# A change to a kernel

A Trainium2 kernel in raw Bass. Each change is traced through the code before it is run; then its result is given, and at the end why.

## The inputs

From the reference program:

~~~python
kernel_name = 'mk_cond_seq_d2_seqx_r2_331cf4'
~~~

The reference program's inputs, by name, type and shape:

~~~text
x: float32 [4, 1024, 512]
cond_1024: float32 [4, 512]
L0_cond_ln_g: float32 [512]
L0_cond_ln_b: float32 [512]
L0_cond_Wg: float32 [512, 512]
L0_cond_bg: float32 [512]
L0_cond_Wb: float32 [512, 512]
L0_cond_bb: float32 [512]
L0_cond_Wqkv: float32 [1536, 512]
L0_cond_bqkv: float32 [1536]
L0_cond_Wp: float32 [512, 512]
L0_cond_bp: float32 [512]
L0_cond_W1: float32 [2048, 512]
L0_cond_b1: float32 [2048]
L0_cond_W2: float32 [512, 2048]
L0_cond_b2: float32 [512]
L1_cond_g1: float32 [512]
L1_cond_w_ada1: float32 [1024, 512]
L1_cond_b_ada1: float32 [1024]
L1_cond_w_qkv: float32 [1536, 512]
L1_cond_b_qkv: float32 [1536]
L1_cond_w_proj: float32 [512, 512]
L1_cond_b_proj: float32 [512]
L1_cond_g2: float32 [512]
L1_cond_w_ada2: float32 [1024, 512]
L1_cond_b_ada2: float32 [1024]
L1_cond_w_fc1: float32 [2048, 512]
L1_cond_b_fc1: float32 [2048]
L1_cond_w_fc2: float32 [512, 2048]
L1_cond_b_fc2: float32 [512]
~~~

## The kernel

This version passes the check below. Parts that the changes do not touch are left out, as marked.

~~~python
from contextlib import ExitStack
from itertools import islice
import concourse.bass as bass
from concourse import mybir
FP32, BF16, F32R = mybir.dt.float32, mybir.dt.bfloat16, mybir.dt.float32r
ALU = mybir.AluOpType
ACT = mybir.ActivationFunctionType
AX = mybir.AxisListType
P = 128
B, T, D = 4, 1024, 512
H, HD = 16, 32
FF = 2048
TT = T // P
# ... lines 14 to 32 left out
PIECES = [[(W_AT[name], a, c, *SHAPES[name]) for name in names for _, k, n in [TERNARY[W_AT[name]]]
# ... lines 34 to 36 left out
ROW = {name: sum(n for _, n in VECTORS[:i]) for i, (name, _) in enumerate(VECTORS)}
ROWS = sum(n for _, n in VECTORS)
# ... lines 39 to 77 left out
class Attention:
# ... lines 79 to 102 left out
    def __init__(self, nc, ctx, sems, name, scale, out_scale, ident, stage, staged, values, tok, ps, prior=None, apart=False):
# ... lines 104 to 115 left out
        if prior:
            self.q, self.k, self.p, self.vx, self.sum_at, self.sum = prior.q, prior.k, prior.p, prior.vx, prior.sum_at, prior.sum
# ... lines 118 to 141 left out
    def buffers(self, nc, sb):
# ... lines 143 to 147 left out
        self.sum = sb("sum", [P, self.NS, HALF], FP32)
# ... lines 149 to 207 left out
    def run_sp(self, sp, b, late, after, extra=None, ready=None):
# ... lines 209 to 233 left out
    def pool_sums(self, M, j):
        pairs, n = divmod(M, H // 2)
        return 4 * self.PER_HALF * M - len(self.DVE_SUMS) * pairs + j + 1 - sum(self.by_dve(M, i) for i in range(j + 1))
    def dve_sums(self, M, j):
        return len(self.DVE_SUMS) * (M // (H // 2)) + sum(self.by_dve(M, i) for i in range(j + 1))
    def sum_tiles(self, eng, M, j):
# ... lines 240 to 242 left out
        return self.sum[:, self.SUM_AT[j], :], [self.key_tile(u, kt) for kt in range(3 * r, min(3 * r + 3, TT))]
# ... lines 244 to 305 left out
    def values_round(self, pe, E, r):
# ... lines 307 to 316 left out
        for c, (half, kt) in enumerate(self.VALUES[r]):
            rounds = [n for n in range(self.ROUNDS) if self.VALUES[n][c][0] == half]
            at = [j for j in used if j // self.PER_HALF == half]
            tile, weights = ((self.sum[:, self.SUM_AT[at[0]], :], self.ones[:, :]) if kt == self.SUM else
# ... lines 321 to 452 left out
def layer0(nc, ins, mod, x_in, x_out, ss1, ident, ps):
    ctx, sems = ExitStack(), Semaphores(nc)
    with ctx:
# ... lines 456 to 461 left out
        def kept(name, shape, other, wanted):
            at = -(-nc.sbuf_base // 32) * 32
            return keep.enter_context(nc.sbuf_tensor(name, shape, FP32)), nc.alloc_sbuf_tensor_at("a_" + other, wanted, F32R, offset=at)
        Pending.xv, h_lo = kept("xv", [P, TT, D], "h_lo", [P, TT, KC, P])
        Pending.tok, h_hi = kept("tok", [P, TT, D], "h_hi", [P, KC, T])
        xv, tok, h_lo, h_hi = Pending.xv[:, :, :], Pending.tok[:, :, :], h_lo[:, :, :, :], h_hi[:, :, :]
        Pending.stage_at = nc.sbuf_base
        stage = Pending.stage = [keep.enter_context(nc.sbuf_tensor(n, [P, KC, T], F32R)) for n in ("qh", "ql", "kh", "kl")]
        s_hi, s_lo = sem("hi"), sem("lo")
        att = Pending.att = Attention(nc, keep, sems, "a_", 1.0, float(D) ** -0.5, ident, stage, (s_hi, s_lo), xv, tok, ps)
        Pending.own_at = -(-nc.sbuf_base // 32) * 32
        w, w_lo = shared("w", [P, KC, 3 * D], "w_lo", [P, KC, 3 * D])
        next_w = Pending.w = nc.alloc_sbuf_tensor_at("a_next_w", [P, KC, 3 * D], BF16, offset=Pending.own_at)
        next_wp = Pending.wp = nc.alloc_sbuf_tensor_at("a_next_wp", [P, KC, D], BF16, offset=Pending.own_at + 6 * KC * D)
        bqk = sb("bqk", [P, 2 * KC], FP32)
        bv = sb("bv", [P, D], FP32)
        mod_p = sb("mod_p", [P, 2 * B * KC], FP32)
        mod_e = sb("mod_e", [P, 4 * B * KC], FP32)
        mod_t = sb("mod_t", [4 * B * KC, P], FP32)
        cT = sb("cT", [P, KC, B], FP32)
        cqT = sb("cqT", [P, KC, B], BF16)
        cam = sb("cam", [B, 1 + B], FP32)
        cs = sb("cs", [P, 6, B], FP32)
        vT = sb("vT", [P, ROWS], FP32)
        emb = sb("emb", [P, 2, 2 * KC, B], FP32)
        unit = sb("all_one", [P, P], FP32)
        r1 = sb("r1", [P, 2, TT], FP32)
        am1 = sb("am1", [P, 5, TT], FP32)
        dq_t = mod_t[0:TT, :]
        part = sb("part", [P, len(PIECES), max(len(g) for g in PIECES)], FP32)
        inv = sb("inv", [P, len(TERNARY)], FP32)
        late = [t[:, :, :].bitcast(FP32).rearrange("p k t -> p (k t)") for t in stage]
        wp = late[0][:, 0:KC * D].rearrange("p (k n) -> p k n", k=KC)
        mod_r = late[0][:, KC * D:(KC + 2) * D].rearrange("p (i d) -> p i d", i=2)
        bp = late[0][:, (KC + 2) * D:(KC + 3) * D]
        oT = late[1].rearrange("p (k t) -> p k t", k=KC)
        h1 = late[2].rearrange("p (t d) -> p t d", t=TT)
        xn = late[3].rearrange("p (t d) -> p t d", t=TT)
        wgb = late[0].rearrange("p (i k n) -> p i k n", i=2, k=KC)
        c4 = late[1][0:B, 0:D]
        vrow = late[1][0:ROWS, D:D + P]
        gb_rows = late[1][0:B, 2 * D:4 * D].rearrange("b (i d) -> b i d", i=2)
        st = sb("st", [P, TT, 6], FP32)
        mv = [sb(f"mv{i}", [P, TT, 2], FP32) for i in range(2)]
        sd = [sb(f"sd{i}", [P, TT], FP32) for i in range(2)]
        rs = [sb(f"rs{i}", [P, TT], FP32) for i in range(2)]
        nm = sb("nm", [P, TT], FP32)
        nmx = sb("nmx", [P, TT], FP32)
        st1 = sb("st1", [P, TT, 6], FP32)
        s_w, s_late = sem("w_in"), sem("late_in")
        s_x, s_res = sem("x_in"), sem("res_in")
        s_store = sem("store")
        s_vf, s_vt = sem("v_front"), sem("v_tail")
        s_var, s_sd = sem("var"), sem("sd_ok")
        s_z = sem("z")
        s_tr, s_trA, s_trF, s_trG, s_trD = sem("tr"), sem("trA"), sem("trF"), sem("trG"), sem("trD")
        s_nm = sem("nm")
        s_ghi, s_glo, s_ones = sem("w_hi"), sem("w_lo"), sem("ones")
        s_gin, s_gout = [sem(f"w_hi_in{g}") for g in range(5)], [sem(f"w_hi_out{g}") for g in range(5)]
        s_qk, s_next = sem("qk"), sem("next_in")
        s_vp, s_val = sem("vp"), sem("val")
        s_op, s_opA, s_opD = sem("op"), sem("opA"), sem("opD")
        s_y, s_xb, s_h1 = sem("y"), sem("xb"), sem("h1")
        s_var1, s_sd1, s_zt, s_hb, s_x1, s_ss = (sem(n) for n in ("var1", "sd1_ok", "zt", "hb", "x1", "ss_ok"))
        s_x0, s_ct, s_gbc, s_gbt = (sem(n) for n in ("x_in_half", "cT_in", "gb_rows", "gb_t"))
        s_small, s_wg, s_wb, s_unit, s_cd, s_cb, s_vt_ps = (sem(n) for n in ("small", "wg_in", "wb_in", "unit_ok", "cd", "cb", "vec_t"))
        s_gb, s_mod0, s_mt0, s_rows0, s_pro = (sem(n) for n in ("gb", "mod0", "mod0_t", "rows0", "v_pro"))
        s_mout, s_wl, s_wsum, s_tot, s_inv, s_wr = (sem(n) for n in ("mout", "wl", "wsum", "tot", "inv_ok", "wr"))
        s_vw, s_clip, s_tern, s_wout = (sem(n) for n in ("v_weights", "clip", "tern", "wout"))
        s_emb, s_ve, s_mode, s_mte, s_rowse = (sem(n) for n in ("emb", "v_emb", "mod_e", "mod_e_t", "rows_e"))
        s_g1_in, s_sd2, s_v1, s_n1, s_n2 = (sem(n) for n in ("g1_in", "sd2", "v_next", "n1", "n2"))
        s_sc1, s_rnd1, s_q1, s_dq, s_qout = (sem(n) for n in ("sc1", "rnd1", "q1", "dq", "q1_out"))
        s_dqt, s_dqrow = sem("dq_t_ps"), sem("dq_row_ok")
        s_gm, s_nmx = sem("gamma"), sem("nmx")
        s_rr, s_xr, s_vl = sem("root_inv"), sem("x_rooted"), sem("v_last")
        UN = 2 * KC
# ... lines 538 to 545 stand in the diff
        TOKENS_AT = {(14, 4): 0, (14, 5): 1, (14, 7): 2, (15, 0): 3, (15, 1): 4, (15, 3): 5}
        COPIED_AT = {(14, 5): 0, (14, 6): 1, (15, 0): 2, (15, 1): 3, (15, 2): 4, (15, 4): 5}
        PART_AT = {(15, 4): ((0, 0),), (15, 5): ((0, 1),), (15, 7): ((0, 2),), (16, 0): ((1, 0),), (16, 1): ((1, 1),),
                   (16, 2): ((1, 2),), (16, 6): ((2, 0),)}
        mods, wq, dws = Pending.mods, Pending.wq, Pending.dws
        pflat = att.p[:, :, :].rearrange("p a n -> p (a n)")
        junk = att.ots[:, :, :].rearrange("p u n -> p (u n)").bitcast(BF16)
        piece = lambda b, j: pflat[:, PIECE * j:PIECE * (j + 1)] if b == 0 else pflat[:, 2 * PIECE + j % 2 * PIECE:2 * PIECE + (j % 2 + 1) * PIECE]
        done = lambda b: sum(len(g) for g in PIECES[:b])
        tensors = lambda b: sum(len(s) for s in STREAMS[:b])
        ORDER = lambda b: (0, 1, 2, 3) if b == 0 else (2, 3, 0, 1)
        def ternary(b, j):
            n = ORDER(b).index(j)
            return junk if n == 0 or b and n == 2 else piece(b, ORDER(b)[n - 1]).bitcast(BF16)[:, 0:PIECE]
        LOADS = lambda b: 16 * (6 * b - 2 if b else 0)
        xs = pflat[:, 0:TT * D].rearrange("p (t d) -> p t d", t=TT)
        buf = lambda b: xs if b < B - 1 else xv
        g1 = att.sum[:, 2:4, :]
        bits = lambda b: [att.vx[1][:, :, :].rearrange("p t d -> p (t d)").bitcast(BF16)] + [buf(b)[:, t, 0:D // 2].bitcast(BF16) for t in range(TT - 1)]
        sums = nc.alloc_sbuf_tensor_at("a_w_hi", [P, 2 * T], F32R, offset=att.sum_at)
        HOMES = [att.q[3][:, :], att.k[3][:, :], sums[:, 0:T], sums[:, T:2 * T]]
        group = lambda g: HOMES[g].rearrange("p (k s c) -> p k s c", k=KC, s=2)
        value_hi = lambda i: HOMES[i].rearrange("p (k n) -> p k n", k=2)
        cut = lambda t, g: t[:, :, 0:2 * D].rearrange("p k (s q c) -> p k s q c", s=2, q=KC)[:, :, :, g, :]
        SD_AT, NORM_AT, LARGEST_AT, SCALE_AT, BITS_AT, DQT_AT, DQROW_AT = 2, 3, 7, 15, 16, 16, 18
        dq_ps = ps[0:TT, 7, P:2 * P]
        OUTS = 16 * (TT + 2)
        SUM_AT = ((4, 5, 6, 7), (None, None, 3, 4), (None, None, 3, 4), (None, None, 3, 4))
        ROUND_AT = ((10, 11, 12, 13),) + ((8, 9, 17, 18),) * 3
        TERN_AT = ((11, 12, 13, 14),) + ((10, 12, 19, 21),) * 3
        TOT_AT, INV_AT = (8, 6, 6, 6), (9, 6, 6, 6)
        EMB_AT, MODE_AT, MTE_AT, ROWSE_AT = 15, 16, 17, 18
        total = lambda i: ps[:, 7, 448 + i:449 + i]
        emb_ps = ps[:, 7, 0:4 * B * KC].rearrange("p (i c b) -> p i c b", i=2, b=B)
        mode_ps = ps[0:4 * B * KC, 7, P:2 * P]
        vec_ps = ps[:, 7, 2 * P:2 * P + ROWS]
        gb_row_ps = ps[0:B, 5:7, :]
        gb_ps = ps[:, 4, P:P + 2 * KC * B].rearrange("p (i c b) -> p i c b", i=2, b=B)
        cam_ps = ps[:, 7, P:P + B]
        mod0_ps = ps[0:2 * B * KC, 7, 0:P]
        across = lambda name, n=KC, at=0: vT[:, ROW[name] + at:ROW[name] + at + n].rearrange("p (c a) -> p c a", a=1).broadcast_to([P, n, B])
        along = lambda i, n: cs[:, i, :].rearrange("p (a b) -> p a b", a=1).broadcast_to([P, n, B])
        table = lambda t, i: t.rearrange("p (b i k) -> p i k b", b=B, i=2)[:, i, :, :]
        mod_col = lambda b, i, k: mod_p[:, 2 * KC * b + KC * i + k:2 * KC * b + KC * i + k + 1]
        UNITS = [(m, c) for q in range(KC) for c in range(2) for m in (q, KC + q)]
        BANKS = (0, 1, 2, 6)
        bank = lambda b, v: Y_BANK[v] if b and v < 4 else ((1, 2, 6, 0) if b else BANKS)[v % 4]
        PRE = 8
        MT = 20
        HALVES = [(c, k) for c in range(2) for k in range(KC)]
        def batches(eng, front, batch):
            front(0)
            for b in range(B):
                batch(b, b == B - 1)
        with nc.Block() as block:
            @block.sync
            def _(sp):
                def front(b):
                    sp.dma_start(xn, x_in[bass.ds(b * T, T), :].rearrange("(t p) d -> p t d", p=P)).then_inc(s_x, 16)
                def weights(b, some):
                    for j in some:
                        i, a, c, k, n = PIECES[b][j]
                        sp.dma_start(piece(b, j).rearrange("p (k n) -> p k n", k=k),
                                     ins["w_" + TERNARY[i][0]][a * P:(a + k) * P, c:c + n].rearrange("(k p) n -> p k n", p=P)).then_inc(s_wl, 16)
                def store_hi(g):
                    for i in range(2) if g == KC else (g,):
                        sp.wait_ge(s_ghi, (KC if g == KC else 0) + i + 1)
                        sp.dma_start(Pending.w_hi[:, (KC if g == KC else 0) + i, :], HOMES[i].bitcast(FP32)).then_inc(s_gout[g], 16)
                def load_hi(g):
                    for i in range(2) if g == KC else (g,):
                        sp.wait_ge(s_gout[g], 32 if g == KC else 16)
                        sp.dma_start(HOMES[i].bitcast(FP32), Pending.w_hi[:, (KC if g == KC else 0) + i, :]).then_inc(s_gin[g], 16)
                def first(b):
                    for lo, landed in ((0, s_x0), (4, s_x)):
                        sp.dma_start(xn[:, lo:lo + 4, :], x_in[lo * P:(lo + 4) * P, :].rearrange("(t p) d -> p t d", p=P)).then_inc(landed, 16)
                    sp.dma_start(cT[:, :, :], ins["cT"].rearrange("(k p) b -> p k b", p=P)).then_inc(s_ct, 16)
# ... lines 622 to 632 left out
                def quantized(b):
                    if b < B - 1:
                        sp.wait_ge(s_wout, 16 * (2 + done(b + 1) - done(1) + 2))
# ... lines 636 to 643 left out
                def batch(b, last):
# ... lines 645 to 653 left out
                    def after():
                        if last:
                            sp.wait_ge(s_wout, 16 * (2 + done(2) - done(1)))
# ... lines 657 to 689 left out
                    if not last:
                        sp.wait_ge(s_wsum, done(b + 1) + 2)
# ... lines 692 to 703 left out
            def _(pool):
# ... lines 705 to 712 left out
                def batch(b, last):
                    if b:
                        shift(b - 1)
                    for n, j in enumerate(ORDER(b)) if b else ():
                        i, a, c, k, cols = PIECES[b][j]
                        pool.wait_ge(s_tern, done(b) + n + 1)
# ... lines 719 to 753 left out
                pool.wait_ge(s_wout, 16 * (2 + done(B) - done(1)))
            @block.tensor
            def _(pe):
# ... lines 757 to 826 left out
                def batch(b, last):
# ... lines 828 to 832 left out
                    for v in range(2 * UN + TT):
# ... lines 834 to 863 left out
                        if v == TOT_AT[b]:
                            for j, (i, _, _, _, _) in enumerate(PIECES[b]):
                                pe.wait_ge(s_wsum, done(b) + j + 1)
# ... lines 867 to 911 left out
            def _(act):
# ... lines 913 to 915 left out
                def modulate(b, some):
                    for n in some:
                        c, k = HALVES[n]
                        to, at = h_hi[:, k, c * HALF:(c + 1) * HALF], ps[:, FRONT_BANK(b)[n], :]
                        if n in EXACT(b):
                            act.wait_ge(s_trG, exacts(b, n) + 1)
                            act.activation(to, at, ACT.Copy).then_inc(s_trA, 1)
                            continue
                        act.wait_ge(s_tr, UN * b + n + 1)
                        act.activation(to, at, ACT.Identity,
                                       bias=mod_col(b, 1, k), scale=mod_col(b, 0, k)).then_inc(s_trA, 1)
                        act.activation(at, at, ACT.Identity,
                                       bias=mod_col(b, 1, k), scale=mod_col(b, 0, k)).then_inc(s_trF, 1)
# ... lines 929 to 931 left out
                        return
                    act.wait_ge(s_qk, 8)
                    for i in range(2):
                        act.wait_ge(s_gout[i], 16)
                        act.activation(value_hi(i), w[:, 2 * i:2 * i + 2, 2 * D:3 * D], ACT.Copy).then_inc(s_ghi, 1)
                def absolute(b, j):
                    act.wait_ge(s_wl, LOADS(b) + 16 * (4 if b == 0 else 2 if j < 2 else 4))
                    act.wait_ge(s_wsum, done(b) + j)
                    act.activation(junk, piece(b, j), ACT.Abs, accum_out=part[:, b, j:j + 1]).then_inc(s_wsum, 1)
                def square(b, t):
                    act.wait_ge(s_x1, TT * b + t + 1 + 1)
                    act.wait_ge(s_ss, TT * b + t + 1)
                    act.activation(att.ots[:, t % 2, :], xs[:, t, :], ACT.Square, accum_out=ss1[:, bass.ds(TT * b + t, 1)]).then_inc(s_ss, 1)
                def root(b):
                    act.wait_ge(s_ss, TT * (b + 1) + 1)
                    act.activation(r1[:, 0, :], ss1[:, TT * b:TT * (b + 1)], ACT.Sqrt, bias=RMS_EPS, scale=1.0 / D).then_inc(s_sd2, 1)
                def first(b):
                    roots(0)
                    act.wait_ge(s_w, 16 * 3)
                    split(0)
                    act.wait_ge(s_mod0, 1)
                    modulate(0, range(UN))
                    att.credits_act(act)
                def rounded(b, t):
                    act.activation(buf(b)[:, t, :], buf(b)[:, t, :], ACT.Identity, bias=MAGIC, scale=am1[:, 3, t:t + 1]).then_inc(s_rnd1, 1)
                def batch(b, last):
                    def unit_work(v):
                        if v in SUM_AT[b]:
                            if b:
                                act.wait_ge(s_ss, TT * b + 1)
                            absolute(b, SUM_AT[b].index(v))
                        if v in ROUND_AT[b]:
                            n = ROUND_AT[b].index(v)
                            j = ORDER(b)[n]
                            i = PIECES[b][j][0]
                            act.wait_ge(s_inv, tensors(b + 1))
                            if b and n >= 2:
                                act.wait_ge(s_wl, LOADS(b) + 16 * 6)
                            act.activation(piece(b, j), piece(b, j), ACT.Identity, bias=MAGIC, scale=inv[:, i:i + 1]).then_inc(s_wr, 1)
                        if b and SCALE_AT <= v < SCALE_AT + TT // 2:
                            act.wait_ge(s_sc1, b)
                            for t in (2 * (v - SCALE_AT), 2 * (v - SCALE_AT) + 1):
                                rounded(b - 1, t)
                    for v, (m, c) in enumerate(UNITS):
                        act.wait_ge(s_qk, 2 * UN * b + v + 1)
                        if b and v in (1, 5):
                            act.wait_ge(s_x1, TT * b + 1 - (TT - 2 if v == 1 else 0))
                        hi = stage[0] if m < KC else stage[2]
                        act.activation(hi[:, m % KC, c * HALF:(c + 1) * HALF], ps[:, bank(b, v), :], ACT.Identity,
                                       bias=bqk[:, m:m + 1]).then_inc(s_hi, 1)
                        if b == 0 and v % 4 == 1:
                            split(v // 4 + 1)
                        if b and v == 0:
                            square(b - 1, TT - 3)
                            square(b - 1, TT - 2)
                        if b and v == 1:
                            square(b - 1, TT - 1)
                            root(b - 1)
                        unit_work(v)
                    for v in range(2 * UN, 2 * UN + TT):
                        unit_work(v)
                    att.m_row(act, H * b, 0, 1)
                    act.wait_ge(s_emb, 1)
                    act.wait_ge(s_qout, OUTS * b)
                    att.warm(act, b)
                    def normalize(t):
                        act.wait_ge(s_nmx, b + 1)
                        act.activation(xn[:, t, :], xn[:, t, :], ACT.Identity, bias=nmx[:, t:t + 1], scale=rs[0][:, t:t + 1]).then_inc(s_z, 1)
                    att.run_act(act, b, upper=lambda: act.wait_ge(s_wout, 16 * (2 + done(b + 1) - done(1))))
                    if not last:
                        roots(b + 1)
                    for i in range(EARLY, len(TOKENS)):
                        k, c = TOKENS[i]
                        act.wait_ge(s_op, len(TOKENS) * b + i + 1)
                        act.activation(oT[:, k, c * HALF:(c + 1) * HALF], ps[:, T_BANK[i], :], ACT.Copy).then_inc(s_opA, 1)
                    for t in range(TT + 5 if last else TT + 1):
# ... lines 1008 to 1013 stand in the diff
                        if t < TT:
                            act.wait_ge(s_var1, TT * b + t + 1)
                            act.activation(sd[1][:, t:t + 1], mv[1][:, t, 1:2], ACT.Sqrt, bias=LN_EPS).then_inc(s_sd1, 1)
                        if 3 <= t < (TT + 3 if last else TT):
                            if not last:
                                act.wait_ge(s_wsum, done(b + 1) + (t - 2) // 2)
                            square(b, t - 3)
                            if last:
                                act.wait_ge(s_ss, TT * b + t - 2 + 1)
                                act.activation(r1[:, 0, t - 3:t - 2], ss1[:, TT * b + t - 3:TT * b + t - 2], ACT.Sqrt, bias=RMS_EPS, scale=1.0 / D).then_inc(s_sd2, 1)
# ... lines 1024 to 1036 stand in the diff
                        act.wait_ge(s_sc1, b + 1)
                        for t in range(TT):
                            rounded(b, t)
                act.sem_inc(s_ss, 1)
                batches(act, first, batch)
                act.wait_ge(s_ss, TT * B + 1)
            @block.vector
            def _(dve):
                FRONT, TAIL = TT + 1 + TT - 1 + 1, 3 * TT
                def stats(ch, t):
                    ch.mark(dve.bn_stats(st[:, t, :], xn[:, t, :]))
                def aggregate(ch):
                    ch.wait_alone()
                    for t in range(TT):
                        ins_ = dve.bn_aggr(mv[0][:, t, :], st[:, t, :])
                        if t < TT - 1:
                            ch.mark(ins_)
                    ins_.then_inc(s_var, 1)
                def normalize(ch, b):
                    dve.wait_ge(s_sd, b + 1)
                    dve.wait_ge(s_var, b + 1)
                    ch.mark(dve.reciprocal(rs[0][:, :], sd[0][:, :]))
                    ch.wait()
                    for t in range(TT):
                        dve.tensor_scalar(xn[:, t, :], xn[:, t, :], mv[0][:, t, 0:1], rs[0][:, t:t + 1],
                                          ALU.subtract, ALU.mult).then_inc(s_z, 1)
                    ch.close()
                def exact(b, n):
                    k, at = HALVES[n][1], ps[:, FRONT_BANK(b)[n], :]
                    dve.wait_ge(s_tr, UN * b + n + 1)
                    dve.tensor_scalar(at, at, mod_col(b, 0, k), mod_col(b, 1, k), ALU.mult, ALU.add).then_inc(s_trG, 1)
                def rest(b, n):
                    c, k = HALVES[n]
                    dve.wait_ge(s_trA, UN * b + n + 1)
                    if n not in EXACT(b):
                        dve.wait_ge(s_trF, UN * b + n + 1 - exacts(b, n))
                    dve.tensor_tensor(h_lo[:, 4 * c:4 * c + 4, k, :], ps[:, FRONT_BANK(b)[n], :].rearrange("p (t c) -> p t c", c=P),
                                      h_hi[:, k, c * HALF:(c + 1) * HALF].rearrange("p (t c) -> p t c", c=P),
                                      ALU.subtract).then_inc(s_trD, 1)
                def modulate(b, half):
                    for k in range(KC):
                        if half == 0:
                            exact(b, KC + k)
                        rest(b, KC * half + k)
                def split(g):
                    if g < KC:
                        dve.wait_ge(s_ghi, g + 1)
                        dve.tensor_tensor(cut(w_lo, g), cut(w, g), group(g), ALU.subtract).then_inc(s_glo, 1)
                        return
                    for i in range(2):
                        dve.wait_ge(s_ghi, KC + i + 1)
                        dve.tensor_tensor(w_lo[:, 2 * i:2 * i + 2, 2 * D:3 * D], w[:, 2 * i:2 * i + 2, 2 * D:3 * D], value_hi(i),
                                          ALU.subtract).then_inc(s_glo, 1)
                def vectors(ch):
                    for i in range(2):
                        dve.wait_ge(s_gb, i + 1)
                        dve.tensor_copy(gb_rows[:, i, :], gb_row_ps[:, i, :]).then_inc(s_gbc, 1)
                    dve.wait_ge(s_small, 16 * (1 + len(VECTORS)))
                    ch.mark(dve.tensor_reduce(cam[:, 0:1], c4, AX.X, ALU.max, apply_absolute_value=True))
                    ch.wait()
                    dve.tensor_scalar(cam[:, 1:1 + B], ident[0:B, 0:B], cam[:, 0:1], None, ALU.mult).then_inc(s_cd, 1)
                    dve.wait_ge(s_vt_ps, 1)
                    ch.mark(dve.tensor_copy(vT[:, :], vec_ps))
                def rows0():
                    dve.wait_ge(s_mt0, 1)
                    dve.tensor_copy(mod_t[0:2 * B * KC, :], mod0_ps).then_inc(s_rows0, 1)
                def conditions(ch):
                    dve.wait_ge(s_cb, 1)
                    ch.mark(dve.tensor_scalar(cs[:, 0, :], cam_ps, Q_EPS, None, ALU.max))
                def condition_bits(ch):
                    ch.wait()
                    ch.mark(dve.reciprocal(cs[:, 1, :], cs[:, 0, :]))
                    ch.mark(dve.tensor_scalar(cs[:, 3, :], cs[:, 0, :], 1.0 / 127.0, None, ALU.mult))
                    ch.wait()
                    ch.mark(dve.tensor_scalar(cs[:, 2, :], cs[:, 1, :], 127.0, None, ALU.mult))
                    ch.wait()
                    ch.mark(dve.tensor_tensor(emb[:, 0, 0:KC, :], cT[:, :, :], along(2, KC), ALU.mult))
# ... lines 1114 to 1178 left out
                def first(b):
# ... lines 1180 to 1196 left out
                    modulate(0, 0)
                    modulate(0, 1)
                    condition_bits(chp)
                def batch(b, last):
                    for v in range(2 * UN + TT):
# ... lines 1202 to 1221 left out
                                                           Q_EPS, ALU.mult, ALU.max))
                                chw.wait()
                                dve.reciprocal(inv[:, i:i + 1], dws[:, i:i + 1]).then_inc(s_inv, 1)
                        if b:
                            if v == SD_AT:
                                chn = Chain(dve, s_v1, NEXT * (b - 1), NEXT)
                                inverse_roots(chn, b - 1)
                                dve.wait_ge(s_store, 16 * TT * b + 16)
                            if NORM_AT <= v < NORM_AT + TT // 2:
                                for t in (2 * (v - NORM_AT), 2 * (v - NORM_AT) + 1):
                                    modulated(b - 1, t)
                            if LARGEST_AT <= v < LARGEST_AT + TT:
                                largest(chn, b - 1, v - LARGEST_AT)
                            if v == SCALE_AT:
                                scales(chn, b - 1)
                                chn.close()
                            if BITS_AT <= v < BITS_AT + TT // 2:
                                for t in (2 * (v - BITS_AT), 2 * (v - BITS_AT) + 1):
                                    eight_bits(b - 1, t)
                            if v == DQROW_AT:
                                token_rows(b - 1)
                        if v in TERN_AT[b]:
                            n = TERN_AT[b].index(v)
                            j = ORDER(b)[n]
                            dve.wait_ge(s_wr, done(b) + n + 1)
                            if n:
                                dve.wait_ge(s_tern, done(b) + n)
                            if b and n == 2:
                                dve.wait_ge(s_wout, 16 * (2 + done(b) - done(1) + 2))
                            dve.tensor_scalar(piece(b, j), piece(b, j), MAGIC, 1.0, ALU.subtract, ALU.min).then_inc(s_clip, 1)
                            dve.wait_ge(s_clip, done(b) + n + 1)
                            dve.tensor_scalar(ternary(b, j), piece(b, j), -1.0, None, ALU.max).then_inc(s_tern, 1)
                        if b == 0 and v == MODE_AT:
                            embeddings()
                        if b == 0 and v == ROWSE_AT:
                            dve.wait_ge(s_mte, 1)
                            dve.wait_ge(s_mout, 16)
                            dve.tensor_copy(mod_t[:, :], mode_ps).then_inc(s_rowse, 1)
                    ch = Chain(dve, s_vf, FRONT * (b + 1), FRONT)
                    def spare(i):
                        if i == 0 and not last:
                            dve.wait_ge(s_x, 16 * (b + 2))
                        if i < TT:
                            if not last:
                                stats(ch, i)
                        if i == TT and not last:
                            aggregate(ch)
                    def extra(k, s):
                        if (k, s) in COPIED_AT:
                            i = COPIED_AT[k, s]
                            n, c = TOKENS[i]
                            dve.wait_ge(s_op, len(TOKENS) * b + i + 1)
                            dve.tensor_copy(oT[:, n, c * HALF:(c + 1) * HALF], ps[:, T_BANK[i], :]).then_inc(s_opD, 1)
                    att.run_dve(dve, b, spare, extra)
                    if not last:
                        dve.wait_ge(s_sd, b + 2)
                        ch.mark(dve.reciprocal(rs[0][:, :], sd[0][:, :]))
                        ch.wait()
                        dve.scalar_tensor_tensor(nmx[:, :], mv[0][:, :, 0], -1.0, rs[0][:, :], ALU.mult, ALU.mult).then_inc(s_nmx, 1)
                        ch.close()
                    cht = Chain(dve, s_vt, TAIL * b, TAIL)
                    chl = Chain(dve, s_vl)
                    if last:
                        dve.wait_ge(s_g1_in, 16 * (b + 1))
                    for t in range(TT + 6 if last else TT + 2):
                        if t < TT:
                            dve.wait_ge(s_y, TT * b + t + 1)
                            dve.wait_ge(s_xb, TT * b + t + 1)
                            dve.tensor_tensor(h1[:, t, :], ps[:, Y_BANK[t], :], h1[:, t, :], ALU.add).then_inc(s_h1, 1)
                        if 1 <= t <= TT:
                            dve.wait_ge(s_sd1, TT * b + t)
                            cht.mark(dve.reciprocal(rs[1][:, t - 1:t], sd[1][:, t - 1:t]))
                            cht.wait()
                            dve.tensor_scalar(nm[:, t - 1:t], mv[1][:, t - 1, 0:1], rs[1][:, t - 1:t], -1.0, ALU.mult, ALU.mult).then_inc(s_nm, 1)
                        if last and t >= 4 and t - 4 < TT:
                            dve.wait_ge(s_sd2, b + t - 3)
                            dve.reciprocal(r1[:, 1, t - 4:t - 3], r1[:, 0, t - 4:t - 3]).then_inc(s_rr, 1)
# ... lines 1299 to 1306 stand in the diff
                        if t < TT:
                            cht.wait_alone()
                            dve.bn_aggr(mv[1][:, t, :], st1[:, t, :]).then_inc(s_var1, 1)
                        if last and 5 <= t < TT + 5:
                            dve.wait_ge(s_xr, t - 5 + 1)
                            dve.tensor_tensor(xv[:, t - 5, :], ps[:, Y_BANK[t - 5], :], g1[:, 0, :], ALU.mult).then_inc(s_n1, 1)
                        if last and t >= 6:
# ... lines 1314 to 1322 stand in the diff
                        token_rows(b)
                        for t in range(TT):
                            eight_bits(b, t)
                chw = Chain(dve, s_vw)
                batches(dve, first, batch)
        sems.clear()
def layer1a(nc, ins, mod, wq, dws, x_in, x_out, ss1, ss2, ident, identb, ps):
    ctx, sems = ExitStack(), Semaphores(nc)
    with ctx:
        sb = lambda n, s, d: ctx.enter_context(nc.sbuf_tensor("b_" + n, s, d))
        sem = lambda n: sems.new("b_" + n)
        xv, tok, stage, w, wp = Pending.xv, Pending.tok, Pending.stage, Pending.w, Pending.wp
        s_hi, s_lo = sem("hi"), sem("lo")
        att = Attention(nc, ctx, sems, "b_", float(HD) ** -0.5, 1.0, ident, stage, (s_hi, s_lo), xv, tok, ps, Pending.att, apart=True)
        loaded = sb("loaded", [P, KC, 4 * D], BF16)
        xqT = sb("xqT", [P, KC, T], BF16)
        bqk = sb("bqk", [P, 2 * KC], FP32)
        am = sb("am", [P, 5, TT], FP32)
        dqc = sb("dqc", [P, TT], FP32)
        amx = sb("amx", [P, TT, 2], FP32)
        dqr = sb("dqr", [P, T], FP32)
        halves = tok[:, :, :].rearrange("p t d -> p (t d)").bitcast(BF16).rearrange("p (t two d) -> p t two d", t=TT, two=2)
        tokqT = halves[:, :, 1, :].rearrange("p t (k c) -> p k t c", k=KC)
        late = [t[:, :, :].bitcast(FP32).rearrange("p k t -> p (k t)") for t in stage]
        xq = late[2][:, 0:2 * T].bitcast(BF16).rearrange("p (t d) -> p t d", t=TT)
        xq = [xq[:, t, :] for t in range(TT)]
        bp = late[2][:, 3 * T:3 * T + D]
        s_w, s_late, s_bv = sem("bqk_in"), sem("late_in"), sem("bv_in")
        s_x, s_dqr, s_store = sem("x_in"), sem("dqr_in"), sem("store")
        s_res = [sem(f"res_in{i}") for i in range(4)]
        s_vt, s_sc, s_rnd, s_q = sem("v_tail"), sem("sc"), sem("rnd"), sem("q")
        s_whole, s_xb, s_ss = sem("whole"), sem("xb"), sem("ss_ok")
        s_next = sem("next_in")
        UN = 4 * KC
        KINDS = {"X": (KC, sem("xt"), sem("xtc")),
                 "QK": (UN, sem("qk"), sem("qf")),
                 "V": (TT, sem("vp"), sem("v_scaled")),
                 "T": (KC, sem("tt"), sem("ttc")),
                 "Y": (TT, sem("y"), sem("x2"))}
        s_vs, s_x2, s_qf = KINDS["V"][2], KINDS["Y"][2], KINDS["QK"][2]
        s_val = sem("val")
        first_xq = [att.q[t // 4][:, :].bitcast(BF16)[:, t % 4 * D:(t % 4 + 1) * D] for t in range(TT)]
        at = lambda name, shape, dtype, offset: nc.alloc_sbuf_tensor_at("b_" + name, shape, dtype, offset=offset)
        next_w1 = Pending.w1 = at("next_w1", [P, KC, FF], BF16, Pending.stage_at)
        next_w2 = Pending.w2 = at("next_w2", [P, FC, D], BF16, Pending.stage_at + 2 * KC * FF)
        next_mod = Pending.mod_r = at("next_mod", [P, B, 2, D], FP32, Pending.stage_at + 2 * KC * FF + 2 * FC * D)
        next_x = Pending.x = at("next_x", [P, B * TT, D], FP32, Pending.stage_at + 2 * KC * FF + 2 * FC * D + 4 * B * 2 * D)
        next_b1 = Pending.b1 = at("next_b1", [P, FF], FP32, Pending.own_at)
        next_b2 = Pending.b2 = at("next_b2", [P, D], FP32, Pending.own_at + 4 * FF)
        bv = late[2][:, 3 * T + D:3 * T + 2 * D]
        tokq = [att.vx[1][:, :, :].rearrange("p t d -> p (t d)").bitcast(BF16)] + [halves[:, t, 0, :] for t in range(TT - 1)]
        xres = att.p[:, 4:8, :].rearrange("p a (h n) -> p (a h) n", h=2)
        def qf(v):
            if v < EARLY:
                return late[v % 4 // 2][:, 3 * T + v % 2 * HALF:3 * T + (v % 2 + 1) * HALF]
            return att.p[:, (v - EARLY) // 2, v % 2 * HALF:(v % 2 + 1) * HALF]
        UNITS = [(m, c) for q in range(KC) for m in (q, KC + q) for c in range(2)]
        EARLY = 8
        BANKS = (0, 1, 2, 6)
        EARLY_V, LEAD = 3, 5
        FIRST = [("X", n) for n in range(KC)] + [("QK", n) for n in range(EARLY)] + [("V", n) for n in range(EARLY_V)]
        SLOT = {(14, 3 + e): e for e in range(KC)} | {(15, s): KC + s for s in range(STEPS)}
        SLOT |= {(H, 0): KC + EARLY, (H, 1): KC + EARLY + 1, (H, att.BEHIND_VALUES): KC + EARLY + 2}
        SCALED_AT = {(H, 1): 0, (H, 2): 1, (H, 3): 2}
        def parts(v):
            m, c = UNITS[v]
            return [x[:, m % KC, c * HALF:(c + 1) * HALF] for x in (stage[0:2] if m < KC else stage[2:4])]
        def products(nxt, tail):
            X, QK, V = [("X", n) for n in range(KC)], [("QK", n) for n in range(UN)], [("V", n) for n in range(TT)]
            T_, Y = [("T", n) for n in range(KC)], [("Y", n) for n in range(TT)]
            both = lambda a, b: [one for pair in zip(a, b) for one in pair]
            if not tail:
                order = X + QK[:EARLY] + both(V, QK[EARLY:])
                chunks = order[-att.PRELUDE:]
            elif not nxt:
                order, chunks = T_ + Y, []
# ... lines 1399 to 1416 left out
        with nc.Block() as block:
# ... lines 1418 to 1473 left out
            def _(pool):
# ... lines 1475 to 1477 left out
                def work(order, nxt, tail):
# ... lines 1479 to 1483 left out
                    def rest(v):
                        pool.wait_ge(s_whole, (UN - EARLY) * nxt + v - EARLY + 1)
                        hi, lo = parts(v)
                        pool.tensor_tensor(lo, qf(v), hi.bitcast(FP32), ALU.subtract).then_inc(s_lo, 1)
                    if tail is None:
                        for t in range(TT):
                            biases((t,))
                            rest(EARLY + t)
# ... lines 1492 to 1502 left out
                    if nxt is not None:
                        for v in range(EARLY, UN):
                            rest(v)
# ... lines 1506 to 1568 left out
            def _(act):
                att.credits_act(act)
                act.sem_inc(s_ss, 1)
# ... lines 1572 to 1603 left out
                def work(order, nxt, tail):
# ... lines 1605 to 1607 left out
                    for i, (kind, n, bank, before, part) in enumerate(order):
# ... lines 1609 to 1617 left out
                        elif kind == "Y":
                            act.wait_ge(s_x2, TT * tail + n + 1)
                            act.activation(tok[:, n, :], xres[:, n, :], ACT.Square, accum_out=ss2[:, bass.ds(TT * tail + n, 1)]).then_inc(s_ss, 1)
# ... lines 1621 to 1637 left out
                act.wait_ge(s_ss, TT * B + 1)
            @block.vector
            def _(dve):
# ... lines 1641 to 1694 left out
                def work(order, nxt, tail):
# ... lines 1696 to 1717 left out
                    if tail is not None:
                        dve.wait_ge(s_ss, TT * (tail + 1) + 1)
# ... lines 1720 to 1724 left out
def layer1b(nc, ins, mod, wq, dws, x_in, out, ss2, identb, ps):
# ... lines 1726 to 1730 left out
    with ctx:
# ... lines 1732 to 1770 left out
        with nc.Block() as block:
# ... lines 1772 to 1793 left out
            def _(pool):
# ... lines 1795 to 1797 left out
                def modulate(n, r):
                    pool.wait_ge(s_xn, n + 1)
                    pool.tensor_tensor(tk[:, r % 2, :], tk[:, r % 2, :], mt(n, 0), ALU.mult).then_inc(s_xm, 1)
# ... lines 1801 to 1805 left out
                steps(((6, modulate), (6, shift), (3, bias)), all_mod)
# ... lines 1807 to 1873 left out
            def _(dve):
# ... lines 1875 to 1883 left out
                def done(i, n, k):
                    dve.wait_ge(s_v[i], CH * n + k)
# ... lines 1886 to 1894 left out
                def clipped(i):
                    def stage(n, r):
                        done(i, n, 1)
                        dve.tensor_scalar(col(i, 1, n), col(i, 0, n), Q_EPS, 1.0 / 127.0, ALU.max, ALU.mult).then_inc(s_v[i], 1)
                    return stage
                def inverse(i):
                    def stage(n, r):
                        done(i, n, 2)
                        dve.reciprocal(col(i, 2, n), col(i, 1, n)).then_inc(s_sc[i], 1)
                    return stage
                def factor(i):
                    def stage(n, r):
                        done(i, n, 1)
# ... lines 1908 to 1988 left out
~~~

## The check

Each version is built for the chip and then run in the instruction-level simulator with its race detector on. The run must end, and the outputs must be finite and agree with the reference within bounds. A version can fail by a data race, a semaphore race, a deadlock, NaN or inf, wrong values, a read of memory that it has not written, or a refusal by the build. The simulator fills memory that was never written with NaN and refuses most reads of bytes that still belong to an earlier tile.

## Change 1, to the kernel above

~~~diff
--- before.py
+++ after.py
@@ -538,8 +538,8 @@
         Y_BANK = (3, 4, 5, 0, 1, 2, 6, 7)
         tail_home = lambda b, t: ps[:, Y_BANK[t], :] if t < 6 or b == B - 1 else xs[:, t, :]
         FRONT_BANK = lambda b: Y_BANK if b else tuple(range(UN))
-        EXACT = lambda b: (5, 7) if b else (4, 5, 6, 7)
-        exacts = lambda b, n: 4 * min(b, 1) + 2 * max(b - 1, 0) + sum(i < n for i in EXACT(b))
+        EXACT = lambda b: (7,) if b else (4, 5, 6, 7)
+        exacts = lambda b, n: 4 * min(b, 1) + max(b - 1, 0) + sum(i < n for i in EXACT(b))
         TOKENS = [(k, c) for c in range(2) for k in range(KC - 1)] + [(KC - 1, 0), (KC - 1, 1)]
         T_BANK = (3, 4, 5, 3, 4, 5, 6, 7)
         EARLY = len(TOKENS) - 2
@@ -1008,6 +1008,8 @@
                         if not last and t < TT // 2:
                             normalize(2 * t)
                             normalize(2 * t + 1)
+                        if not last and 3 <= t:
+                            modulate(b + 1, (t - 3,))
                         if 1 <= t <= TT:
                             act.wait_ge(s_nm, TT * b + t)
                             act.activation(tail_home(b, t - 1), h1[:, t - 1, :], ACT.Identity, bias=nm[:, t - 1:t], scale=rs[1][:, t - 1:t]).then_inc(s_zt, 1)
@@ -1024,13 +1026,13 @@
                         if last and t >= 4 and t - 4 < TT:
                             act.wait_ge(s_rr, t - 3)
                             act.activation(ps[:, Y_BANK[t - 4], :], xs[:, t - 4, :], ACT.Copy, scale=r1[:, 1, t - 4:t - 3]).then_inc(s_xr, 1)
-                        if not last and 4 <= t:
-                            modulate(b + 1, (t - 4,))
-                        if not last and t in (3, 5):
+                        if not last and t == 3:
                             act.wait_ge(s_ss, TT * b + t - 2 + 1)
-                            absolute(b + 1, (t - 3) // 2)
+                            absolute(b + 1, 0)
                     if not last:
-                        modulate(b + 1, range(5, UN))
+                        modulate(b + 1, range(6, UN))
+                        act.wait_ge(s_ss, TT * b + TT - 3 + 1)
+                        absolute(b + 1, 1)
                         act.wait_ge(s_wsum, done(b + 1) + 2)
                     if last:
                         att.warm(act, b + 1)
@@ -1299,8 +1301,8 @@
                         if 2 <= t < TT + 2:
                             dve.wait_ge(s_zt, TT * b + t - 1)
                             dve.tensor_tensor(xs[:, t - 2, :], tail_home(b, t - 2), mod_r[:, 0, :], ALU.mult).then_inc(s_gm, 1)
-                        if t >= 6 and not last:
-                            rest(b + 1, t - 6)
+                        if t >= 4 and not last:
+                            rest(b + 1, t - 4)
                         if t < TT:
                             dve.wait_ge(s_h1, TT * b + t + 1)
                             cht.mark(dve.bn_stats(st1[:, t, :], h1[:, t, :]))
@@ -1314,9 +1316,8 @@
                             largest(chl, b, t - 6)
                     cht.close()
                     if not last:
-                        for n in EXACT(b + 1):
-                            exact(b + 1, n)
-                        for n in range(4, UN):
+                        exact(b + 1, 7)
+                        for n in (6, 7):
                             rest(b + 1, n)
                     if last:
                         scales(chl, b)
~~~

### Trace

1. Hunks, in order.
   - Hunk 1: `EXACT` for b > 0 shrinks from (5, 7) to (7,), and `exacts` uses one per later batch. It touches the counts of `s_trG` and `s_trF`, and PSUM bank 2.
   - Hunk 2: ACT tail gains `modulate(b + 1, (t - 3,))` before the `s_nm` wait (`s_tr`, `s_trA`, `s_trF`, banks `Y_BANK[n]`, `h_hi`).
   - Hunk 3: the old `modulate` at t-4 goes. `absolute(b + 1, 0)` stays at t == 3. `absolute(b + 1, 1)` moves from t == 5 to after the loop, behind `range(6, UN)` (`junk`, `part`, `s_wsum`, `s_wl`, `s_ss`).
   - Hunk 4: DVE `rest(b + 1, t - 4)` starts at t = 4 (`h_lo`, `s_trD`).
   - Hunk 5: after the DVE loop, `exact(b + 1, 7)`, then `rest` for 6 and 7.

2. Do the new exact counts agree? Batch 0 keeps (4, 5, 6, 7), so `s_trG` ends at 4 and `s_trF` at 4. For batch 1, `exacts(1, 7)` is 4 + 0 + 0 = 4, and ACT waits `s_trG` >= 5, which `exact(1, 7)` supplies. For batch 2 it is 5, wait 6; for batch 3, 6, wait 7. In `rest`, `s_trF` for batch 1, n = 0 is 8 + 1 - 4 = 5, against 4 + 1 increments. Batch 2, n = 0 gives 16 + 1 - 5 = 12, against 4 + 7 + 1 = 12. The counts match.

3. Is every n covered once? ACT runs t = 0..8, so t = 3..8 gives n = 0..5, then 6, 7. DVE runs t = 0..9, so t = 4..9 gives n = 0..5, then 6, 7. Both orders ascend, so the counted waits on `s_trA` and `s_trD` keep their meaning. `exact(b + 1, 7)` sits on DVE ahead of `rest` 6, and needs only `s_tr` for n = 7. ACT reaches n = 7 after n = 6, and n = 6 needs nothing from `exact`. No cycle appears there.

4. Does the earlier `modulate` wait on something ACT itself still owes? At ACT t = 3 it wants transpose 0 of the next batch in bank `Y_BANK[0]` = 3. That bank holds `tail_home(b, 0)`, last read by DVE's `s_gm` step at t = 2, which needs `s_zt` count 1. ACT issued that at t = 1. DVE's `s_sd1` wait at t = 2 is count 2, met by ACT t = 0 and 1. In general, ACT t wants tile t-3 released, which DVE does at its t-1 after `s_zt` count t-2; ACT has issued t-1 of them. The input `xn` tiles 0..3 are normalized at ACT t = 0, 1 and tiles 4..7 by t = 3, ahead of n = 4 at t = 7. The PE waits themselves are left out, so only this much can be shown.

5. Are `h_hi` and `h_lo` free that early? They alias `tok` and `xv`. ACT has waited on `s_op` for the last entries of `TOKENS` before its tail loop, and PE matmuls complete in program order per the Trainium skill's TensorE page, so the token products are over. DVE writes `h_lo` only behind `s_trA`, hence behind that same point. Other readers of these buffers lie partly in omitted lines.

6. What waits belong to the moved `absolute`? Each one waits `s_wsum` >= `done(b) + j` and adds one on completion. The printed increment of `s_wsum` is this line alone. It runs once per piece: batch 0 at `SUM_AT[0]` = (4, 5, 6, 7), and later batches run pieces 2 and 3 at v = 3, 4, pieces 0 and 1 coming from the previous tail. With four pieces per batch, `done(1)` = 4, and the count is 4 when batch 0's tail starts.

7. The consumer of those counts in the same ACT loop is unchanged: `if not last: act.wait_ge(s_wsum, done(b + 1) + (t - 2) // 2)`, inside `if 3 <= t < (TT + 3 if last else TT)`. It protects `att.ots`, since `junk` is a view of it and `square` writes `att.ots[:, t % 2, :]`. By hand for b = 0:
   - t = 3: wait 4 + 0 = 4, met. `square(0, 0)` raises `s_ss` from 1 to 2. Then the kept branch waits `s_ss` >= 2, and `absolute(1, 0)` takes `s_wsum` to 5.
   - t = 4: wait 4 + 1 = 5, met.
   - t = 5: 3 // 2 = 1, wait 5, met. Previously `absolute(1, 1)` followed here and gave 6; now nothing does.
   - t = 6: 4 // 2 = 2, wait 6. The count is 5.

8. Could anything else bring the sixth increment? `absolute(1, 1)` is later on the same ACT queue, after t = 6, 7, 8 and `modulate(1, range(6, UN))`. The Trainium skill's TensorE page calls the ScalarE queue strict FIFO, so it cannot pass the blocked wait. A hidden extra increment would break the exact condition in `absolute` itself and PE's `s_wsum` wait `done(b) + j + 1`, both of which number pieces exactly. The loop end also waits for `done(b + 1) + 2`, which agrees with two per tail.

9. Consequence: ACT stops at t = 6 of batch 0's tail, having issued `s_sd1` for tile 6 and `s_zt` for tile 5. DVE then cannot get `s_zt` for tile 6 or `s_sd1` for tile 7 and stops too. This holds on every schedule, independent of timing.

10. Remaining place: the post-loop `s_ss` wait is TT*b + 6, which squares 0..4 would meet (1 + 5), but for batch 0 control never gets there. The old guard's purpose, ordering `ots` reuse, needs no separate verdict.

11. Weighing: the count edits in steps 2 and 3 hold, and the earlier modulation shows no printed cycle. The certain fault is ACT waiting for `s_wsum` = 6 at t = 6 while its own supplier was moved behind the loop. The forecast is a deadlock in the first batch's tail, ahead of any value comparison.

Verdict before the run: it deadlocks (chance of passing: 2 in 100).

### Result

The version deadlocked.

~~~text
DeadlockException: Deadlock detected!
simulate(): machine quiescent with 8 timeline(s) still parked — deadlock:
  Core 0: ACT waits for an instruction of its own.
  Core 0: ACT is stuck at I-15140 (EventSemaphore, just before kernel.py:944): a_wsum (Sem195) is 5 and must be >= 6. ACT I-15166 (Activation, kernel.py:940) would add 1, but comes 15 instructions after this wait, on the same engine; 10 more instructions would add to it.
  Core 0: PE is stuck at I-6077 (EventSemaphore, just before kernel.py:860): a_trA (Sem143) is 12 and must be >= 16. ACT I-15143 (Activation, kernel.py:925) would add 1, but comes 2 instructions after I-15140, where ACT is stuck; 19 more instructions would add to it.
  Core 0: SP is stuck at I-296 (DMACopy, kernel.py:608): a_wsum (Sem195) is 5 and must be >= 6. ACT I-15166 (Activation, kernel.py:940) would add 1, but comes 15 instructions after I-15140, where ACT is stuck; 10 more instructions would add to it.
  Core 0: PL is stuck at I-1557 (EventSemaphore, just before kernel.py:745): a_zt (Sem173) is 6 and must be >= 7. ACT I-15146 (Activation, kernel.py:1015) would add 1, but comes 4 instructions after I-15140, where ACT is stuck; 25 more instructions would add to it.
  Core 0: DVE is stuck at I-19557 (Reciprocal, kernel.py:1295): a_sd1_ok (Sem172) is 7 and must be >= 8. ACT I-15148 (Activation, kernel.py:1018) would add 1, but comes 5 instructions after I-15140, where ACT is stuck; 24 more instructions would add to it.
~~~

## Trying a fix

Steps 7 and 8 found it: at `a_wsum` 5, ACT's wait for 6 is `done(b + 1) + (t - 2) // 2` at `t` = 6, ahead of `absolute(b + 1, 1)`. The guard must count only the one `absolute` inside the loop: 4 at `t` = 3, then 5.

~~~diff
--- before.py
+++ after.py
@@ -1019,5 +1019,5 @@
                         if 3 <= t < (TT + 3 if last else TT):
                             if not last:
-                                act.wait_ge(s_wsum, done(b + 1) + (t - 2) // 2)
+                                act.wait_ge(s_wsum, done(b + 1) + min(t - 3, 1))
                             square(b, t - 3)
                             if last:
~~~

ACT now finishes its tail loop: squares 1 to 4 wait for one `absolute`, and the moved one waits for five squares before reusing `junk`. The wait for `done(b + 1) + 2` still protects `ots` in the next batch. PE, SP, Pool and DVE were parked only behind ACT. The remaining risk is a race from the earlier writes to `h_hi` and `h_lo`, whose other readers are partly left out; a pass is likely. Chance of passing: 86 in 100.

The patched version passed the check.

The patched version passed in the simulator and was not run on a chip. The patch cures the fault and adds no order: `square` still waits for `absolute(b + 1, 0)` before it reuses `att.ots`, and only the count that no earlier instruction could supply is gone. It gives up no part of the change. Moving `absolute(b + 1, 1)` back to `t` = 5 would also put its increment ahead of the guard, but would take back that part of the change (not run). The exact-count and modulation hunks passed only together, so none is proven alone.

## Why change 1 failed

The rule comes from the code and the message: a wait cannot be met by a later increment of its own queue. The Trainium skill's TensorE page calls the ScalarE queue strict FIFO, so a chip would hang too (not run). Before the change, `absolute(b + 1, 1)` ran at the end of t = 5, one trip before the guard first asked for its increment.

The trace in hindsight. The forecast was right. Step 7 decided it, by running the unchanged wait trip by trip, and step 8 placed the only supplier behind it.

Step 8 is false where it says a hidden increment "would break the exact condition in `absolute` itself": `wait_ge` there, like the PE wait that the step also names, is a lower bound, so an extra increment could let either pass early. The message settles the doubt by giving the count.

The message also confirms step 9 through `a_zt` and `a_sd1_ok`. The value of `a_trA` is eight from batch 0 plus n = 0 to 3, so the earlier modulation of step 4 did run up to the blocked wait. Steps 4 and 5 left the PE waits and other readers to omitted lines; the patched version supports them within the simulator. No second fault showed.

To carry over. When an increment is moved later on an engine's queue, recount every wait on that semaphore that the same queue now meets before it, trip by trip, including waits in unchanged lines between the hunks.
